# A change to a kernel

A Trainium2 kernel in raw Bass. Each change is traced through the code before it is run; then its result is given, and at the end why.

## The inputs

From the reference program:

~~~python
kernel_name = 'mk_decoder_postln_d2_seqx_r4_0fb831'
~~~

The reference program's inputs, by name, type and shape:

~~~text
x: float32 [8, 256, 256]
ctx_1024: float32 [8, 256, 256]
L0_attn_Wq: float32 [256, 256]
L0_attn_Wk: float32 [256, 256]
L0_attn_Wv: float32 [256, 256]
L0_attn_Wo: float32 [256, 256]
L0_attn_bo: float32 [256]
L0_attn_ln_g: float32 [256]
L0_attn_ln_b: float32 [256]
L0_attn_q_gamma: float32 [64]
L0_attn_k_gamma: float32 [64]
L0_xattn_wq_w: float32 [256, 1024]
L0_xattn_wq_b: float32 [1024]
L0_xattn_wk_w: float32 [256, 1024]
L0_xattn_wk_b: float32 [1024]
L0_xattn_wv_w: float32 [256, 1024]
L0_xattn_wv_b: float32 [1024]
L0_xattn_mk: float32 [1, 128, 1024]
L0_xattn_mv: float32 [1, 128, 1024]
L0_xattn_wo_w: float32 [1024, 256]
L0_xattn_wo_b: float32 [256]
L0_ffn_gamma: float32 [256]
L0_ffn_beta: float32 [256]
L0_ffn_Wr: float32 [256, 8]
L0_ffn_br: float32 [8]
L0_ffn_W1: float32 [8, 256, 1024]
L0_ffn_b1: float32 [8, 1024]
L0_ffn_W2: float32 [8, 1024, 256]
L0_ffn_b2: float32 [8, 256]
L1_attn_A_log: float32 [256, 16]
L1_attn_D: float32 [256]
L1_attn_dt_proj_w: float32 [256, 64]
L1_attn_dt_proj_b: float32 [256]
L1_attn_x_proj_w: float32 [64, 256]
L1_attn_B_proj_w: float32 [16, 256]
L1_attn_C_proj_w: float32 [16, 256]
L1_xattn_Wq: float32 [256, 256]
L1_xattn_bq: float32 [256]
L1_xattn_Wk: float32 [256, 256]
L1_xattn_bk: float32 [256]
L1_xattn_Wv: float32 [256, 256]
L1_xattn_bv: float32 [256]
L1_xattn_Wo: float32 [256, 256]
L1_xattn_bo: float32 [256]
L1_ffn_Wg: float32 [256, 8]
L1_ffn_Wu: float32 [8, 256, 512]
L1_ffn_Wd: float32 [8, 512, 256]
L1_ffn_W1: float32 [256, 512]
L1_ffn_W2: float32 [512, 256]
~~~

## The kernel

This version passes the check below. Parts that the changes do not touch are left out, as marked.

~~~python
import concourse.bass as bass
from concourse import mybir
from contextlib import ExitStack
ALU = mybir.AluOpType
ACT = mybir.ActivationFunctionType
AX = mybir.AxisListType
TOP_K = 2
SLOTS = 256
LN_EPS = 1e-5
RMS_EPS = 1e-8
SCALE = 64 ** -0.5
DT_MIN, DT_MAX = 0.001, 0.1
def attention_layers(nc, sems, x_in, ctx_in, x, empty, w):
    fp32, fp32r = mybir.dt.float32, mybir.dt.float32r
    B, S, D = x_in.shape
    HX, MEM = 16, w["mvx"].shape[0]
    P0, PX = 2, HX // 2
    ND, KD = S // 128, D // 128
# ... lines 19 to 28 left out
    with ctx:
        def sb(n, shape, dt=fp32):
            return ctx.enter_context(nc.sbuf_tensor(f"a_{n}", shape, dt))
        def sem(n):
            sems.append(nc.alloc_semaphore(f"a_{n}"))
            return sems[-1]
# ... lines 35 to 54 left out
        xT = pair_of("xT", [128, KD, S])
# ... lines 56 to 63 left out
        xn = sb("xn", [128, ND, D])
# ... lines 65 to 72 left out
        ident = sb("ident", [128, 128])
# ... lines 74 to 84 left out
        ps = [ctx.enter_context(nc.psum_tensor(f"a_ps{n}", [128, 512], fp32)) for n in range(8)]
# ... lines 86 to 219 left out
        with nc.Block() as block:
# ... lines 221 to 254 left out
            def _(pool):
                nc.gpsimd.memset(ident[:], 0.0).then_inc(s_gc, 1)
# ... lines 257 to 270 left out
                def low_rows(b):
                    pool.wait_ge(high, HIGH["xnT", b] + 1)
                    nc.gpsimd.tensor_tensor(xT[1][:], xnf[:], xT[0][:], ALU.subtract).then_inc(xT_low, 1)
# ... lines 274 to 302 left out
            def _(act):
# ... lines 304 to 307 left out
                def drain(kind, b):
# ... lines 309 to 333 left out
                    elif kind == "x1T":
                        nc.scalar.copy(xT[0][:], by_kd(bank[:])).then_inc(high, 1)
# ... lines 336 to 360 left out
                for v in range(FIRST, END):
# ... lines 362 to 368 left out
                    if m is not None:
                        act.wait_ge(o_raw, m + 1)
                        dst = oTs[0][:, m % P0, :] if m < SELF_PAIRS else oT[0][:, m % PX, :]
                        nc.scalar.copy(dst, ps[BANK["pv", m]][:, 0:S]).then_inc(o_high, 1)
# ... lines 373 to 386 left out
            def _(dve):
# ... lines 388 to 402 left out
                def low_part(kind, b):
# ... lines 404 to 413 left out
                    elif kind == "x1T":
                        nc.vector.tensor_tensor(xT[1][:], by_kd(bank[:]), xT[0][:], ALU.subtract).then_inc(x1_low, 1)
# ... lines 416 to 451 left out
                for v in range(FIRST, END):
# ... lines 453 to 462 left out
                    if m is not None:
                        dve.wait_ge(o_high, m + 1)
                        parts = [t_[:, m % P0, :] for t_ in oTs] if m < SELF_PAIRS else [t_[:, m % PX, :] for t_ in oT]
                        nc.vector.tensor_tensor(parts[1], ps[BANK["pv", m]][:, 0:S], parts[0], ALU.subtract).then_inc(o_split, 1)
# ... lines 467 to 654 left out
def moe_layer(nc, block, sems, name, x, x_out, ready, arrivals, carried, early_loads, w_router, b_router, ln_rows, w_up, b_up, w_down, b_down, table, results, act, shared, renorm):
    fp32, fp32r, i32, u32 = mybir.dt.float32, mybir.dt.float32r, mybir.dt.int32, mybir.dt.uint32
    D = x.shape[2]
    T = x.shape[1] * 128
    F = w_up.shape[3]
    E = w_router.shape[1]
    KD, FT, TT = D // 128, F // 128, T // 128
# ... lines 662 to 668 left out
    assert 2 * DOUBLES + SINGLES == HALVES and DOUBLES >= SINGLES
    ORDER = list(range(TILES_ROUTED))
    assert TILES_SHARED % 2 == 0 and KD == 2 and FT % 4 == 0
    AHEAD = 3 if FT > 4 else 2
    X_STEP = FT - 2
    assert X_STEP > FT - 1 - AHEAD and (shared or 3 < FT - AHEAD)
    GROUP = 4
    GROUPS = TT // GROUP
    ENDS = (0, 2, 5, TT // 2, TT // 2 + 3, TT - 2, TT)
    PARTS = [slice(a, b) for a, b in zip(ENDS, ENDS[1:])]
    LAST = len(PARTS) - 1
    PAIRS = 2 * TT
# ... lines 681 to 701 left out
    assert parts_of(TILES - SINGLES) == 1 and parts_of(TILES - SINGLES - 1) == 2
# ... lines 703 to 706 left out
    assert TILES_SHARED % Y_BUFS == 0
    def rows_ready(eng):
        for of, count in ready:
            eng.wait_ge(of, count)
    ctx = ExitStack()
    with ctx:
        def sb(n, shape, dt=fp32):
            return ctx.enter_context(nc.sbuf_tensor(f"{name}_{n}", shape, dt))
        def sem(n):
# ... lines 716 to 724 stand in the diff
        br = sb("br", [128, E])
        ident = carried["ident"] if shared else sb("ident", [128, 128])
# ... lines 727 to 736 left out
        prob = carried["logits"] if shared else sb("prob", [128, TT, E])
# ... lines 738 to 745 left out
        slot_hi = sb("slot_hi", [128, PAIRS])
        slot_lo = sb("slot_lo", [128, PAIRS])
        digits = sb("digits", [128, PAIRS, 2, COLS], fp32r)
# ... lines 749 to 765 left out
        slot_i = sb("slot_i", [128, 2, PAIRS], i32)
# ... lines 767 to 773 left out
        xT = sb("xT", [128, 2, 2, KD, SLOTS], fp32r)
        if arrivals is None:
            w1 = [carried["up"]] + [sb(f"w1_{b}", [128, KD, F])[:] for b in range(1, W_BUFS)]
            w2 = [carried["down"]] + [sb(f"w2_{b}", [128, FT, D])[:] for b in range(1, W_BUFS)]
# ... lines 778 to 782 left out
        w1s = [carried["up_parts"] if shared and b == 0 else [sb(f"w1s{b}{h}", [128, KD, F], fp32r)[:] for h in range(2)] for b in range(W_SETS)]
        w2s = [carried["down_parts"] if shared and b == 0 else [sb(f"w2s{b}{h}", [128, FT, D], fp32r)[:] for h in range(2)] for b in range(W_SETS)]
# ... lines 785 to 808 left out
        ps = [ctx.enter_context(nc.psum_tensor(f"{name}_ps{n}", [128, 512], fp32)) for n in range(8)]
# ... lines 810 to 838 left out
        s_rows = [sem(f"s_rows{n}") for n in range(2)]; s_router = sem("s_router"); s_bias = sem("s_bias"); s_ident = sem("s_ident"); s_gconst = sem("s_gconst"); s_centred = sem("s_centred"); s_scaled = sem("s_scaled"); s_inverse = sem("s_inverse")
        s_xn = sem("s_xn"); s_tr = sem("s_tr"); s_ev = sem("s_ev"); s_logit = sem("s_logit")
        s_soft = sem("s_soft"); s_exp = sem("s_exp"); s_hot = sem("s_hot"); s_cnt = sem("s_cnt")
        s_te = sem("s_te"); s_stored = [sem(f"s_stored{g}") for g in range(GROUPS)]; s_dve = sem("s_dve")
# ... lines 843 to 851 left out
        y_copied = sem("y_copied")
        s_wt = sem("s_wt"); s_by_number = sem("s_by_number"); s_low_hot = sem("s_low_hot"); s_numbers = sem("s_numbers"); s_from = sem("s_from"); s_by_weight = sem("s_by_weight"); s_weights = sem("s_weights"); s_pool = sem("s_pool"); weighted = sem("weighted"); landed = [sem(f"landed{b}") for b in range(Y_BUFS)]; b1_loaded = [sem(f"b1_loaded{b}") for b in range(B_BUFS)]
# ... lines 854 to 860 left out
        def _(sp):
            rows_ready(sp)
            if ln_rows is not None:
                for n in range(2):
                    sp.dma_start(bcast[:, n, :], ln_rows[n].partition_broadcast(128)).then_inc(s_rows[n], 16)
# ... lines 866 to 896 left out
            for g in range(GROUPS):
                t = slice(g * GROUP, (g + 1) * GROUP)
                if ln_rows is not None:
                    sp.wait_ge(s_xn, (g + 1) * GROUP)
                sp.dma_start(by_token[:, t, :], x[:, t, :] if ln_rows is None else xn_group(g)).then_inc(s_stored[g], 16)
# ... lines 902 to 916 left out
            for of, count in last_landed:
                sp.wait_ge(of, count)
# ... lines 919 to 933 left out
        def _(pool):
            rows_ready(pool)
            if not shared:
                nc.gpsimd.memset(ident[:], 0.0).then_inc(s_ident, 1)
# ... lines 938 to 993 left out
            def scatter_rows(j):
                q, b = j - TILES_SHARED, j % Y_BUFS
                pool.wait_ge(y_copied, q + 3)
# ... lines 997 to 999 left out
            if ln_rows is not None:
                pool.wait_ge(s_rows[1], 16)
                for t in range(TT):
                    pool.wait_ge(s_scaled, t + 1)
                    nc.gpsimd.tensor_tensor(xn_of(t), xn_of(t), bcast[:, 1, :], ALU.add).then_inc(s_xn, 1)
            for g in range(GROUPS):
                pool.wait_ge(s_stored[g], 16)
# ... lines 1007 to 1029 left out
        def _(act_e):
            rows_ready(act_e)
            def take_root(cols, count):
                act_e.wait_ge(s_var, count)
# ... lines 1034 to 1045 left out
            def scale_row(t):
                if t % GROUP == 0:
                    act_e.wait_ge(s_inverse, t // GROUP + 1)
                act_e.wait_ge(s_centred, t + 1)
                nc.scalar.activation(xn_of(t), xn_of(t), ACT.Copy, scale=rstd[:, t:t + 1]).then_inc(s_scaled, 1)
            for g in range(GROUPS if not shared else 0):
# ... lines 1052 to 1055 left out
                for t in range(g * GROUP, (g + 1) * GROUP):
                    act_e.wait_ge(s_tr, t + 1)
# ... lines 1058 to 1067 left out
            if shared:
                for n in range(2):
                    act_e.wait_ge(s_tr, n + 1)
# ... lines 1071 to 1100 left out
            def result(j):
# ... lines 1102 to 1105 left out
                if q == 0:
                    act_e.wait_ge(weighted, 1)
                for s in range(parts_of(j)):
                    last = nc.scalar.activation(yrow[:, b, s, :], ps_y[j % 2][:, s, :], ACT.Copy, scale=row_w[:, half_at(j) + s:half_at(j) + s + 1])
                last.then_inc(y_copied, 1)
            def split_x_high(j):
                act_e.wait_ge(xT_raw, j + 3)
                view = ps_t[:, 0:KD * SLOTS].rearrange("p (k n) -> p k n", k=KD)
                if parts_of(j) == 2:
                    nc.scalar.copy(xT[:, j % 2, 0], view).then_inc(xT_high, 1)
                else:
                    nc.scalar.copy(xT_whole[:, j % 2], view[:, :, 0:128]).then_inc(xT_split, 1)
            act_e.sem_inc(y_copied, 2)
# ... lines 1119 to 1141 left out
            if arrivals is None:
                for n, part in enumerate(PARTS):
                    take_root(part, (GROUPS if ln_rows is not None else 0) + n + 1)
                    if n < LAST:
# ... lines 1146 to 1149 left out
                act_e.wait_ge(s_norm, LAST)
        @block.vector
        def _(dve):
# ... lines 1153 to 1175 left out
            for g in range(GROUPS):
                if b_down is not None and g == 1:
                    dve.wait_ge(s_ctb, 32)
# ... lines 1179 to 1187 stand in the diff
                        nc.vector.scalar_tensor_tensor(xn_of(t), x[:, t, :], mv[:, t, 0:1], bcast[:, 0, :], ALU.subtract, ALU.mult).then_inc(s_centred, 1)
                    inverse_root(slice(g * GROUP, (g + 1) * GROUP), s_inverse)
            def softmax_scores():
# ... lines 1191 to 1196 left out
                else:
                    dve.wait_ge(s_logit, 2)
                    dve.wait_ge(*carried["logits_in"])
                    link(nc.vector.tensor_copy(prob[:, TT - GROUP:TT, :], logits[:, TT - GROUP:TT, :]))
# ... lines 1201 to 1288 left out
            def low_digits(c):
                n = slice(c * PAIRS // 4, (c + 1) * PAIRS // 4)
                nc.vector.tensor_tensor(low_hot[:, n, :], iota_lo[:].unsqueeze(1).to_broadcast([128, PAIRS // 4, 128]),
                                        slot_lo[:, n].unsqueeze(2).to_broadcast([128, PAIRS // 4, 128]), ALU.is_equal).then_inc(s_low_hot, 1)
# ... lines 1293 to 1297 left out
            def weights_of_slots():
                dve.wait_ge(s_weights, 1)
                nc.vector.tensor_reduce(row_w[:], ps_wt.rearrange("p v n -> p n v"), AX.X, ALU.add).then_inc(weighted, 1)
# ... lines 1301 to 1341 left out
            def add_constant(t):
                if t == 0:
                    dve.wait_ge(s_ctr, 1)
                dve.wait_ge(s_double, t // GROUP + 1)
                nc.vector.scalar_tensor_tensor(x[:, t, :], ps_ct, wsum[:, t:t + 1], x[:, t, :], ALU.mult, ALU.add).then_inc(s_sum, 1)
            def split_x(j):
# ... lines 1348 to 1350 left out
                nc.vector.tensor_tensor(xT[:, b, 1], view, xT[:, b, 0], ALU.subtract).then_inc(xT_split, 1)
            def add_shared(j):
                rows_of = x[:, 2 * j:2 * j + 2, :]
                dve.wait_ge(h_used, j * FT + FT + FT + 1)
                if j % 2 == 0:
                    dve.wait_ge(s_stored[2 * j // GROUP], 16)
# ... lines 1357 to 1394 left out
            if shared:
                dve.wait_ge(carried["low"], FT)
            dve.sem_inc(w_low_pool, lows_to(-1 + shared, FT - 1, False))
            dve.sem_inc(w_low_dve, lows_to(-1 + shared, FT - 1, True))
            if not shared:
# ... lines 1400 to 1408 left out
                tile_experts()
                ranks()
                slot_numbers()
# ... lines 1412 to 1417 stand in the diff
            if shared:
                split_x(0)
                softmax_scores()
# ... lines 1421 to 1456 left out
            if arrivals is None:
# ... lines 1458 to 1464 left out
                inverse_root(PARTS[LAST])
                for t in range(PARTS[LAST].start, TT):
# ... lines 1467 to 1470 left out
        def _(pe):
# ... lines 1472 to 1474 left out
            if shared:
                pe.wait_ge(carried["ident_made"], 2)
            else:
                pe.wait_ge(s_ident, 2)
            def constant(e):
                pe.wait_ge(s_ctp, 1)
                pe.wait_ge(s_ctw[e % CT_RING], (e // CT_RING + 1) * 16)
                for ft in range(FT):
                    c = slice(ft % 4 * 32, ft % 4 * 32 + 32)
                    last = nc.tensor.matmul(ps_ct[c, :], b1_all[:, e, ft:ft + 1].to_broadcast([128, 32]), ct_w[e % CT_RING][:, ft, :],
                                            start=(e == 0 and ft < 4), stop=(e == E - 1 and ft >= FT - 4))
                last.then_inc(s_ctm, 1)
            def router_logits(t):
                pe.wait_ge(s_ev, t + 1)
                if t == 0:
                    pe.wait_ge(s_router, 16)
                for k in range(KD):
# ... lines 1492 to 1497 stand in the diff
                if t >= 2:
                    pe.wait_ge(s_ev, t - 1)
                for k in range(KD):
                    last = nc.tensor.transpose(ps_h[t % 2][:, k * 128:(k + 1) * 128], (x[:, t, :] if ln_rows is None else xn_of(t))[:, k * 128:(k + 1) * 128], ident[:])
                last.then_inc(s_tr, 1)
# ... lines 1503 to 1506 left out
            def last_columns(n):
                for k in range(KD):
                    for s in range(2):
                        last = nc.tensor.transpose(ps_h[2 + n][:, k * 256 + s * 128:k * 256 + s * 128 + 128], x[:, TT - GROUP + 2 * n + s, k * 128:k * 128 + 128], ident[:])
                last.then_inc(s_tr, 1)
            def last_logits(n):
                pe.wait_ge(s_ev, n + 1)
                for s in range(2):
                    t = TT - GROUP + 2 * n + s
# ... lines 1516 to 1525 left out
            def numbers_of_slots():
                pe.wait_ge(s_by_number, 1)
                for n in range(PAIRS):
                    if n % (PAIRS // 4) == 0:
                        pe.wait_ge(s_low_hot, n // (PAIRS // 4) + 1)
                    last = nc.tensor.matmul(ps_id, low_hot[:, n, :], digits[:, n, 0, :], start=(n == 0), stop=(n == PAIRS - 1))
# ... lines 1532 to 1536 left out
            def weights_by_slot():
                pe.wait_ge(s_by_weight, 1)
                for n in range(PAIRS):
                    last = nc.tensor.matmul(ps_wt, low_hot[:, n, :], digits[:, n, :, :], start=(n == 0), stop=(n == PAIRS - 1))
# ... lines 1541 to 1552 stand in the diff
                if routed(j):
                    pe.wait_ge(xrow_loaded[b], transfers(j, 2))
                pe.wait_ge(xT_split, j + 2)
                for k in range(KD):
                    for s in range(parts_of(j)):
                        row = xrow[:, b, s, k * 128:(k + 1) * 128] if routed(j) else x[:, 2 * j + s, k * 128:(k + 1) * 128]
                        last = nc.tensor.transpose(ps_t[:, k * SLOTS + s * 128:k * SLOTS + (s + 1) * 128], row, ident[:])
                last.then_inc(xT_raw, 1)
            def up(j, ft):
# ... lines 1562 to 1572 left out
                for k in range(KD):
                    if parts_of(j) == 1:
                        last = nc.tensor.matmul(ps_hid[ft % RING][:, 0:128], arrived(number)[0][:, k, of], xT_whole[:, j % 2, k, :], start=(k == 0), stop=(k == KD - 1))
                    else:
                        for wp, xp in ((0, 0), (1, 0), (0, 1)):
                            last = nc.tensor.matmul(ps_hid[ft % RING], w1s[wb][wp][:, k, of], xT[:, j % 2, xp, k, :],
                                                    start=(k == 0 and wp == 0 and xp == 0), stop=(k == KD - 1 and xp == 1))
                last.then_inc(h_raw, 1)
            def down(j, ft):
                number, half, wb = weights_of(j)
                if ft == 0 and j >= 2:
                    if routed(j - 2):
                        pe.wait_ge(y_copied, j - 2 - TILES_SHARED + 3)
# ... lines 1586 to 1599 left out
                                                w2s[wb][wp][:, ft, :], start=(ft == 0 and s == 0 and hp == 0 and wp == 0),
                                                stop=(ft == FT - 1 and wp == 1 and s == parts_of(j) - 1))
                last.then_inc(h_used, 1)
# ... lines 1603 to 1608 stand in the diff
                transposes(1)
            else:
                transposes(0)
# ... lines 1612 to 1631 left out
def state_space_and_linear_layers(nc, block, sems, used_sems, x, arrivals, carried, early, S, w, ctx_in, lw):
    fp32 = mybir.dt.float32
    TT, D = x.shape[1:]
    T, KD = TT * 128, D // 128
    N = w["a_log"].shape[2]
    R = w["dt_w"].shape[0]
    W = 512
    CH, NB, TC = T // W, W // S, W // 128
    UNITS = CH * N
    H_RING, HC_RING, BC_RING, I_RING, LAG, PERIOD = 4, 4, 5, 3, 2, 7
    assert KD == 2 and N == 16 and R == 64 and W % S == 0 and TC == 4
    arrived_rows, arrived_parts, arrived_sems = arrivals
    assert arrived_parts == [slice(0, 2), slice(2, 4)] + [slice(c * TC, c * TC + TC) for c in range(1, CH)]
    LAST = CH - 1
    early, last_landed = early
    proj, dtw, dtb, dskip, neg_a, early_loaded = early["proj"], early["dtw"], early["dtb"], early["dskip"], early["neg_a"], early["done"]
    def experts_done(eng):
        for of, count in last_landed:
            eng.wait_ge(of, count)
    ctx = ExitStack()
    with ctx:
        def sb(n, shape, dt=fp32):
            return ctx.enter_context(nc.sbuf_tensor(f"s_{n}", shape, dt))
        def sem(n):
            sems.append(nc.alloc_semaphore(f"s_{n}"))
            return sems[-1]
        xT = sb("xT", [128, KD, 2 * W])
        delta = sb("delta", [128, KD, 2 * W])
        dx = sb("dx", [128, KD, 2 * W])
        ident = sb("ident", [128, 128])
        diag = sb("diag", [128, KD, 128])
        rbc = sb("rbc", [128, 2 * W])
        inp = sb("inp", [128, I_RING, KD * W])
        h = sb("h", [128, H_RING, KD * W])
        hc = sb("hc", [128, HC_RING, KD * W])
        bc_rows = sb("bc_rows", [128, BC_RING, 2, W])
        ysum = sb("ysum", [128, 2, KD * W])
# ... lines 1669 to 1694 left out
        filler = hc[:, HC_RING - 1, 0:W]
        decay_ps = [ctx.enter_context(nc.psum_tensor(f"s_dps{n}", [128, W], fp32)) for n in range(3)]
        b_ps = ctx.enter_context(nc.psum_tensor("s_bps", [128, W], fp32))
        y_ps = ctx.enter_context(nc.psum_tensor("s_yps", [128, KD * W], fp32))
        j_banks = [ctx.enter_context(nc.psum_tensor(f"s_jps{n}", [128, W], fp32)) for n in range(2)]
        halves = lambda a: a.rearrange("p (k s) -> p k s", k=KD)
        cols = lambda c: slice(c % 2 * W, (c % 2 + 1) * W)
        after_first = lambda a: a.rearrange("p (b s) -> p b s", b=NB)[:, :, 1:S]
        ON_POOL = 3
        SUM_AT, STATS_M_AT, ROOT_M_AT, NORM_M_AT = {3: (0, 2, 4, 6), 4: (12, 14, 18, 22)}, {3: 9, 4: 24}, {3: 11, 4: 27}, {3: 13, 4: 29}
        AHEAD_JOBS = {1: "T0", 2: "T1", 3: "R", 4: "D0", 5: "D1"}
# ... lines 1706 to 1716 stand in the diff
            return ([f"{AHEAD_JOBS[n]}.{c + 1}"] if n in AHEAD_JOBS and c + 1 < CH else []) + ([f"{BEHIND_JOBS[n]}.{c - 1}"] if n in BEHIND_JOBS and c >= 1 else [])
        SEQS, ND = T // S, S // 128
        LINEAR_JOBS = {0: (("Lc", 1), ("LcT", 0)), 1: (("Lk", 0),), 2: (("LM", 1),), 3: (("Lv", 0),), 4: (("LW", 1),), 5: (("Lb", 1),), 6: (("LkR", 0),)}
        assert PERIOD * (SEQS + 1) < UNITS
        def linear_jobs_at(u):
            return [(job, u // PERIOD - behind) for job, behind in LINEAR_JOBS[u % PERIOD] if 0 <= u // PERIOD - behind < SEQS]
        def sequence_at(u, n):
            return u // PERIOD if u % PERIOD == n and u // PERIOD < SEQS else None
# ... lines 1725 to 1731 stand in the diff
        bank_of = lambda name: j_banks[NUMBER[name] % 2][:]
        bc_table = nc.dram_tensor("s_bc_table", (CH, N, 2, W), fp32).ap()
        bc_stored = sem("bc_stored"); bc_in = [sem(f"bc_in{r}") for r in range(BC_RING)]
        s_gc = sem("s_gc")
        m_added = sem("m_added"); m_half = sem("m_half"); m_sum = sem("m_sum"); m_stats = sem("m_stats"); m_var = sem("m_var"); m_eps = sem("m_eps"); m_root = sem("m_root"); m_mean = sem("m_mean"); m_shift = sem("m_shift"); m_norm = sem("m_norm")
        f_stats = sem("f_stats"); f_var = sem("f_var"); f_eps = sem("f_eps"); f_root = sem("f_root"); f_norm = sem("f_norm")
        j_raw = sem("j_raw"); j_act = sem("j_act"); j_dve = sem("j_dve")
# ... lines 1739 to 1745 stand in the diff
        SUMMED = lambda c: COUNT[f"Z1.{c}"]
        @block.sync
        def _(sp):
# ... lines 1749 to 1758 left out
            for c in range(CH):
                sp.wait_ge(j_act, COUNT[f"R.{c}"])
                for k in range(2):
                    sp.dma_start(bc_table[c, :, k, :], rbc[k * N:(k + 1) * N, cols(c)]).then_inc(bc_stored, 16)
                sp.wait_ge(bc_stored, 32 * c + 32)
                for n in range(N):
                    u = c * N + n
                    if u >= BC_RING:
                        sp.wait_ge(weighted, u - BC_RING + 1)
# ... lines 1768 to 1770 left out
                    if u == LOADS_AT:
                        sp.wait_ge(m_added, 2 * ON_POOL)
                        sp.wait_ge(m_sum, 2 * (len(arrived_parts) - ON_POOL))
                        for dst, src in [(carried["wr"], carried["router"])] + carried["loads"]:
                            sp.dma_start(dst, src).then_inc(carried["loaded"], 16)
        @block.gpsimd
        def _(pool):
            experts_done(pool)
            nc.gpsimd.memset(ident[:], 0.0).then_inc(s_gc, 1)
# ... lines 1780 to 1784 left out
            nc.gpsimd.affine_select(out=ident[:], in_=ident[:], compare_op=ALU.not_equal, fill=1.0, base=0,
# ... lines 1786 to 1815 left out
            def times_x(c):
                pool.wait_ge(dt_ready, c)
                pool.wait_ge(j_act, COUNT[f"T1.{c}"])
                nc.gpsimd.tensor_tensor(dx[:, :, cols(c)], delta[:, :, cols(c)], xT[:, :, cols(c)], ALU.mult).then_inc(dx_ready, 1)
# ... lines 1820 to 1839 left out
            def low_part(n):
                pool.wait_ge(carried["high"], n + 1)
                of = lambda up, down: chunk_of(n, up, down)
                nc.gpsimd.tensor_tensor(of(carried["up_parts"][1], carried["down_parts"][1]), of(carried["up"], carried["down"]),
                                        of(carried["up_parts"][0], carried["down_parts"][0]), ALU.subtract).then_inc(carried["low"], 1)
            for n in range(ON_POOL):
                arrived_root(n)
            for u in range(UNITS):
# ... lines 1848 to 1852 left out
                if u >= HC_RING:
                    pool.wait_ge(pe_summed, u - HC_RING + 1)
                nc.gpsimd.tensor_tensor(halves(hc[:, u % HC_RING, :]), halves(h[:, u % H_RING, :]),
                                        bc_rows[:, u % BC_RING, 1, :].unsqueeze(1).to_broadcast([128, KD, W]), ALU.mult).then_inc(weighted, 1)
# ... lines 1857 to 1862 left out
                if u == IDENT_AT:
                    pool.wait_ge(m_sum, 2 * (len(arrived_parts) - ON_POOL))
                    nc.gpsimd.memset(carried["ident"], 0.0).then_inc(carried["ident_made"], 1)
                    pool.wait_ge(carried["ident_made"], 1)
                    nc.gpsimd.affine_select(out=carried["ident"], in_=carried["ident"], compare_op=ALU.not_equal, fill=1.0, base=0,
                                            pattern=[[-1, 128]], channel_multiplier=1).then_inc(carried["ident_made"], 1)
# ... lines 1869 to 1891 left out
        def _(act):
# ... lines 1893 to 1897 left out
            def columns(c, half):
                b = taken(f"T{half}.{c}")
                at = c % 2 * W + half * 256
                nc.scalar.copy(xT[:, :, at:at + 256].rearrange("p k (t s) -> p t k s", t=2),
# ... lines 1902 to 1917 left out
            def decays(u, k):
                c, n, half = u // N, u % N, 2 * u + k
                if u == 0:
                    act.wait_ge(dt_first, k + 1)
                elif half == 2 * N * c:
# ... lines 1923 to 1944 left out
            def behind(c, job):
                if job[0] == "Y":
                    rows_back(c, int(job[1]))
# ... lines 1948 to 1954 stand in the diff
                t = c * TC + half * 2
                nc.scalar.copy(x[:, t:t + 2, :], b.rearrange("p (t d) -> p t d", t=2)).then_inc(j_act, 1)
            def linear(job, b):
# ... lines 1958 to 1982 left out
            def logits(c):
                b = taken(f"H.{c}")
                if c == 0:
                    act.wait_ge(m_sum, 2 * (len(arrived_parts) - ON_POOL))
                nc.scalar.copy(carried["logits"][:, c * TC:(c + 1) * TC, :], b[:, 0:TC * E].rearrange("p (t e) -> p t e", t=TC)).then_inc(j_act, 1)
            def router(job, c):
                if job == "H":
                    logits(c)
                else:
                    router_columns(c, int(job[1]))
            def high_part(n):
                act.wait_ge(carried["loaded"], 48)
                nc.scalar.copy(chunk_of(n, carried["up_parts"][0], carried["down_parts"][0]), chunk_of(n, carried["up"], carried["down"])).then_inc(carried["high"], 1)
# ... lines 1996 to 2018 left out
            for u in range(UNITS):
                c, n = u // N, u % N
# ... lines 2021 to 2028 left out
                if c + 1 < CH:
# ... lines 2030 to 2035 left out
                if c >= 1:
                    if n == EVAC_AT:
                        total(c - 1)
                    if n in BEHIND_JOBS:
                        behind(c - 1, BEHIND_JOBS[n])
# ... lines 2041 to 2045 left out
                for job, of in router_jobs_at(u):
                    router(job, of)
                if u in HIGH_AT:
                    high_part(HIGH_AT.index(u))
                if sequence_at(u, 3) is not None:
# ... lines 2051 to 2065 stand in the diff
                name = f"D{k}.{c}"
                dve.wait_ge(j_raw, NUMBER[name] + 1)
                nc.vector.tensor_scalar(delta[:, k, cols(c)], bank_of(name), dtb[:, k:k + 1], 20.0, ALU.add, ALU.min).then_inc(j_dve, 1)
            def first_inputs(k):
# ... lines 2070 to 2072 left out
                nc.vector.tensor_tensor(dx[:, k, cols(0)], delta[:, k, cols(0)], xT[:, k, cols(0)], ALU.mult).then_inc(dx_first, 1)
                dve.wait_ge(dx_first, k + 1)
                dve.wait_ge(b_copied, 1)
                nc.vector.tensor_tensor(inp[:, 0, k * W:(k + 1) * W], dx[:, k, cols(0)], b_ps[:], ALU.mult).then_inc(inp_ready, 1)
            def inputs(u):
                c, n = u // N, u % N
# ... lines 2079 to 2083 left out
                nc.vector.tensor_tensor(halves(inp[:, u % I_RING, :]), dx[:, :, cols(c)], b_ps[:].unsqueeze(1).to_broadcast([128, KD, W]), ALU.mult).then_inc(inp_ready, 1)
            def row_statistics(c, z):
                dve.wait_ge(j_act, COUNT[f"Y1.{c}"]) if z == "y" else dve.wait_ge(j_dve, SUMMED(c))
# ... lines 2087 to 2125 left out
            def last_statistics(i):
                z, half = "yz"[i // 2], i % 2
                if z == "y":
                    dve.wait_ge(j_act, COUNT[f"Y{half}.{LAST}"])
                    dve.wait_ge(s_shift["y"], LAST)
                else:
                    dve.wait_ge(j_dve, COUNT[f"Z{half}.{LAST}"])
                    dve.wait_ge(s_shift["z"], LAST)
# ... lines 2134 to 2171 left out
            for u in range(UNITS):
# ... lines 2173 to 2183 left out
                if u >= H_RING:
                    dve.wait_ge(weighted, u - H_RING + 1)
                for k in range(KD):
                    dve.wait_ge(inp_ready, u + 2 if u >= 1 else k + 1)
                    dve.wait_ge(decayed, 2 * u + k + 1)
                    of = slice(k * W, (k + 1) * W)
# ... lines 2190 to 2207 left out
            attended(LAST, 0)
            last_statistics(2)
            attended(LAST, 1)
# ... lines 2211 to 2214 left out
        def _(pe):
            def start(name):
                j = NUMBER[name]
                if j >= 2:
                    before = JOBS[j - 2]
# ... lines 2220 to 2224 left out
            def columns(c, half):
                bank = start(f"T{half}.{c}")
                pe.wait_ge(m_norm, half + 1 if c == 0 else c + 2)
                for t in range(2):
                    for k in range(KD):
                        at = t * 256 + k * 128
                        last = nc.tensor.transpose(bank[:, at:at + 128], x[:, c * TC + half * 2 + t, k * 128:k * 128 + 128], ident[:])
                last.then_inc(j_raw, 1)
            def projected(c):
                bank = start(f"R.{c}")
                pe.wait_ge(j_act, COUNT[f"T1.{c}"])
                for k in range(KD):
                    last = nc.tensor.matmul(bank, proj[:, k, :], xT[:, k, cols(c)], start=(k == 0), stop=(k == KD - 1))
# ... lines 2238 to 2240 left out
                pe.wait_ge(j_act, COUNT[f"R.{c}"])
                nc.tensor.matmul(bank, dtw[:, k * 128:k * 128 + 128], rbc[:, cols(c)], start=True, stop=True).then_inc(j_raw, 1)
            def accumulate(u):
# ... lines 2244 to 2257 stand in the diff
                for t in range(2):
                    for k in range(KD):
                        at = t * 256 + k * 128
                        of = k * W + (half * 2 + t) * 128
                        last = nc.tensor.transpose(bank[:, at:at + 128], ysum[:, c % 2, of:of + 128], ident[:])
                last.then_inc(j_raw, 1)
            def columns_again(c, half):
                bank, b = start(f"X{half}.{c}"), 2 * c + half
                if c < LAST:
# ... lines 2267 to 2269 left out
                for k in range(KD):
                    for t in range(ND):
                        at = k * S + t * 128
                        last = nc.tensor.transpose(bank[:, at:at + 128], x[:, b * ND + t, k * 128:k * 128 + 128], ident[:])
# ... lines 2274 to 2281 left out
            def router_columns(c, half):
                bank, b = start(f"G{half}.{c}"), 2 * c + half
                pe.wait_ge(s_norm["z"], c + 1)
                for k in range(KD):
                    for t in range(ND):
                        at = k * S + t * 128
                        last = nc.tensor.transpose(bank[:, at:at + 128], x[:, b * ND + t, k * 128:k * 128 + 128], ident[:])
                last.then_inc(j_raw, 1)
            def logits(c):
                bank = start(f"H.{c}")
                pe.wait_ge(j_act, COUNT[f"G1.{c}"])
                pe.wait_ge(carried["loaded"], 48)
                for t in range(TC):
                    half, at = t // ND, t % ND * 128
                    for k in range(KD):
                        last = nc.tensor.matmul(bank[:, t * E:(t + 1) * E], xnT[:, half, k, at:at + 128], carried["wr"][:, k, :], start=(k == 0), stop=(k == KD - 1))
                last.then_inc(j_raw, 1)
            def router(job, c):
                if job == "H":
                    logits(c)
                else:
                    router_columns(c, int(job[1]))
            def behind(c, job):
                {"Y": rows_back, "X": columns_again, "Z": attended}[job[0]](c, int(job[1]))
            def linear(job, b):
                bank = start(f"{job}.{b}")
                if job == "LcT":
                    pe.wait_ge(cx_in[b % 2], 16 * (b // 2) + 16)
                    for k in range(KD):
                        for t in range(ND):
                            at = k * S + t * 128
                            last = nc.tensor.transpose(bank[:, at:at + 128], cx[:, b % 2, t, k * 128:k * 128 + 128], ident[:])
# ... lines 2314 to 2343 left out
                else:
                    nc.tensor.matmul(bank[:, 0:D], ident[:], lbo[:], start=True, stop=False)
# ... lines 2346 to 2348 left out
            def keep_clock(count):
                for n in range(count):
                    nc.tensor.matmul(y_ps[:, 0:W], ident[:], filler, start=True, stop=True)
            def occupy(count):
                for n in range(count):
                    nc.tensor.matmul(decay_ps[0][:, 0:D], x[:, 0, 0:128], x[:, 1, :], start=True, stop=True)
# ... lines 2355 to 2364 left out
            nc.tensor.matmul(b_ps[:], ident[:, 0:1].to_broadcast([128, 128]), rbc[:, cols(0)], start=True, stop=True).then_inc(b_copied, 1)
            steps(0, 1)
            for u in range(UNITS):
                c, n = u // N, u % N
                if u == 1:
                    pe.wait_ge(l_w, 144)
                if u == N:
# ... lines 2372 to 2374 left out
                if c + 1 < CH and n in AHEAD_JOBS:
# ... lines 2376 to 2382 left out
                if c >= 1 and n in BEHIND_JOBS:
                    behind(c - 1, BEHIND_JOBS[n])
                for job, b in linear_jobs_at(u):
                    linear(job, b)
                for job, of in router_jobs_at(u):
                    router(job, of)
            for u in range(UNITS - LAG, UNITS):
                accumulate(u)
            pe.wait_ge(scanned, 2 * UNITS)
# ... lines 2392 to 2401 stand in the diff
    fp32, fp32r = mybir.dt.float32, mybir.dt.float32r
    sb = lambda n, shape, dt=fp32: ctx.enter_context(nc.sbuf_tensor(f"carried_{n}", shape, dt))
    E, KD, F = w_router.shape[1], w_up.shape[2], w_up.shape[3]
    FT, D = w_down.shape[2], w_down.shape[3]
# ... lines 2406 to 2408 left out
    return {"up": up, "down": down, "up_parts": up_parts, "down_parts": down_parts, "ident": sb("ident", [128, 128])[:], "wr": sb("wr", [128, KD, E])[:], "logits": sb("logits", [128, TT, E])[:],
            "floats": 3 * KD * F + 3 * FT * D + 128 + KD * E + TT * E,
            "loads": [(up, w_up[E]), (down, w_down[E])], "router": w_router.rearrange("(k p) e -> p k e", p=128),
            "loaded": nc.alloc_semaphore("carried_loaded"), "high": nc.alloc_semaphore("carried_high"), "low": nc.alloc_semaphore("carried_low"),
            "ident_made": nc.alloc_semaphore("carried_ident")}
def decoder(nc, a, out):
    fp32 = mybir.dt.float32
    B, S, D = a["x"].shape
    T = B * S
# ... lines 2418 to 2429 left out
    with nc.sbuf_tensor("tokens", [128, T // 128, D], fp32) as tokens:
        attention_layers(nc, sems, a["x"], a["ctx"], tokens, tables, a)
        layer_ends()
        with nc.Block() as block:
            with ExitStack() as ctx:
                sb = lambda n, shape: ctx.enter_context(nc.sbuf_tensor(n, shape, fp32))
                with nc.sbuf_tensor("arrived", [128, T // 128, TOP_K, D], fp32) as arrived:
                    pass
                carried = carried_parts(nc, ctx, T // 128, a["up1"], a["down1"], a["wr1"])
                ctx.enter_context(nc.sbuf_tensor("rest", [128, T // 128 * TOP_K * D - carried["floats"]], fp32))
# ... lines 2440 to 2448 left out
                rows_done = state_space_and_linear_layers(nc, block, sems, expert_sems, tokens, arrivals, carried, (early, last_landed), S, a, a["ctx"], {n[2:]: t for n, t in a.items() if n.startswith("l_")})
                moe_layer(nc, block, sems, "m1", tokens, flat(out), rows_done, None, carried, None, a["wr1"], None, None, a["up1"], None, a["down1"], None,
# ... lines 2451 to 2489 left out
~~~

## The check

Each version is built for the chip and then run in the instruction-level simulator with its race detector on. The run must end, and the outputs must be finite and agree with the reference within bounds. A version can fail by a data race, a semaphore race, a deadlock, NaN or inf, wrong values, a read of memory that it has not written, or a refusal by the build. The simulator fills memory that was never written with NaN and refuses most reads of bytes that still belong to an earlier tile.

## Change 1, to the kernel above

~~~diff
--- before.py
+++ after.py
@@ -716,9 +716,11 @@
             sems.append(nc.alloc_semaphore(f"{name}_{n}"))
             return sems[-1]
         if ln_rows is not None:
-            xn_ring = sb("xn", [128, 2 * GROUP, D])
-            xn_of = lambda t: xn_ring[:, t % (2 * GROUP), :]
-            xn_group = lambda g: xn_ring[:, g % 2 * GROUP:(g % 2 + 1) * GROUP, :]
+            with nc.sbuf_tensor(f"{name}_xn", [128, TT, D], fp32) as xn:
+                pass
+            assert PAIRS * 128 == TT * D
+            xn_of = lambda t: xn[:, t, :]
+            xn_group = lambda g: xn[:, g * GROUP:(g + 1) * GROUP, :]
         low_hot = sb("low_hot", [128, PAIRS, 128], fp32r)
         bcast = sb("bcast", [128, 2, D])
         wr = carried["wr"] if shared else sb("wr", [128, KD, E])
@@ -1179,9 +1181,6 @@
                     nc.vector.tensor_scalar(b1_all[:], b1_all[:], 0.0, None, ALU.max).then_inc(s_ctp, 1)
                 if ln_rows is not None:
                     norm_stats(slice(g * GROUP, (g + 1) * GROUP))
-                    if g >= 2:
-                        dve.wait_ge(s_stored[g - 2], 16)
-                        dve.wait_ge(s_tr, (g - 1) * GROUP)
                     if g == 0:
                         dve.wait_ge(s_rows[0], 16)
                     for t in range(g * GROUP, (g + 1) * GROUP):
@@ -1412,6 +1411,9 @@
                 slot_digits()
                 high_digits()
                 numbers_by_high_digit()
+                for g in range(GROUPS):
+                    dve.wait_ge(s_stored[g], 16)
+                dve.wait_ge(s_tr, TT)
                 for c in range(4):
                     low_digits(c)
                 slot_rows()
@@ -1492,6 +1494,12 @@
                     last = nc.tensor.matmul(ps_lg[:, t * E:(t + 1) * E], xT_r[:, t % 2, k, :], wr[:, k, :],
                                             start=(k == 0), stop=(k == KD - 1))
                 last.then_inc(s_logit, 1)
+            def occupy(count):
+                for n in range(count):
+                    nc.tensor.matmul(ps[5][:, 0:D], ident[:], bcast[:, 1, :], start=True, stop=True)
+            if not shared:
+                pe.wait_ge(s_rows[1], 16)
+                occupy(4)
             for t in range(TT if not shared else 0):
                 if ln_rows is not None:
                     pe.wait_ge(s_xn, t + 1)
@@ -1541,12 +1549,17 @@
                 last.then_inc(s_weights, 1)
             if not shared:
                 constant(0)
+                occupy(12)
                 count_slots()
-                for e in range(1, 5):
+                for e in range(1, 4):
                     constant(e)
+                occupy(6)
+                constant(4)
+                occupy(8)
                 numbers_of_slots()
                 for e in range(5, E):
                     constant(e)
+                occupy(4)
                 pe.wait_ge(s_from, 1)
             def transposes(j):
                 b = j % 2
@@ -1603,6 +1616,7 @@
             if shared:
                 last_columns(0)
                 last_columns(1)
+                pe.wait_ge(*carried["logits_in"])
                 transposes(0)
                 last_logits(0)
                 last_logits(1)
@@ -1706,11 +1720,11 @@
         SOFT_AT, CLIP_AT, DX_AT = 6, 7, 10
         EVAC_AT, BEHIND_JOBS = 1, {2: "Y0", 3: "Y1", 8: "X0", 9: "X1", 10: "Z0", 11: "Z1"}
         STATS_AT, ROOT_AT, NORM_AT = {"y": 4, "z": 12}, {"y": 4, "z": 12}, {"y": 7, "z": 14}
-        ROUTER_JOBS = {15: ("G0", 1), 0: ("G1", 2), 4: ("H", 2)}
-        LOADS_AT, IDENT_AT, HIGH_AT, LOW_AT = 28, 35, (52, 53, 54, 55), (53, 54, 55, 58)
+        ROUTER_JOBS = {15: ("G0", 1), 0: ("G1", 2), 7: ("H", 2)}
+        LOADS_AT, IDENT_AT, HIGH_AT, LOW_AT = 28, 35, (52, 53, 54, 55), (53, 55, 59, 61)
         E, FT = carried["wr"].shape[2], carried["down"].shape[1]
         def router_jobs_at(u):
-            return [(job, u // N - behind) for job, behind in [ROUTER_JOBS[u % N]] if u // N >= behind] if u % N in ROUTER_JOBS else []
+            return [(job, u // N - behind) for job, behind in [ROUTER_JOBS[u % N]] if 0 <= u // N - behind < LAST - 1] if u % N in ROUTER_JOBS else []
         def chunk_of(c, up, down):
             return up[:, :, c * 128:(c + 2) * 128] if c % 2 == 0 else down[:, c - 1:c + 1, :]
         def jobs_at(c, n):
@@ -1725,7 +1739,7 @@
         JOBS = [f"{j}.0" for j in AHEAD_JOBS.values()]
         for u in range(UNITS):
             JOBS += jobs_at(u // N, u % N) + [f"{job}.{b}" for job, b in linear_jobs_at(u)] + [f"{job}.{c}" for job, c in router_jobs_at(u)]
-        JOBS += [f"Y0.{LAST}", f"Y1.{LAST}", f"G1.{LAST - 1}", f"H.{LAST - 1}"] + [f"{j}.{LAST}" for j in BEHIND_JOBS.values() if j[0] != "Y"]
+        JOBS += [f"{j}.{LAST}" for j in BEHIND_JOBS.values()] + [f"{j}.{LAST - 1}" for j in ("G0", "G1", "H")]
         NUMBER = {j: i for i, j in enumerate(JOBS)}
         on_dve = lambda j: j[0] in "DZ"
         COUNT = {j: sum(on_dve(m) == on_dve(j) for m in JOBS[:i + 1]) for j, i in NUMBER.items()}
@@ -1739,7 +1753,7 @@
         dt_exp = sem("dt_exp"); dt_soft = sem("dt_soft"); dt_first = sem("dt_first"); dx_first = sem("dx_first"); dt_ready = sem("dt_ready"); dx_ready = sem("dx_ready")
         a_exp = sem("a_exp"); a_ready = sem("a_ready"); d_ready = sem("d_ready"); diag_ready = sem("diag_ready"); cut = sem("cut")
         inp_ready = sem("inp_ready"); decayed = sem("decayed"); scanned = sem("scanned")
-        weighted = sem("weighted"); pe_summed = sem("pe_summed"); y_total = sem("y_total"); y_copied = sem("y_copied")
+        weighted = sem("weighted"); pe_summed = sem("pe_summed"); y_copied = sem("y_copied")
         l_w = sem("l_w"); cx_in = [sem("cx_in0"), sem("cx_in1")]; k_maxed = sem("k_maxed"); k_exped = sem("k_exped"); k_recip = sem("k_recip"); k_soft = sem("k_soft"); masked = sem("masked")
         b_copied = sem("b_copied"); biased_rows = sem("biased_rows")
         s_stats, s_var, s_eps, s_rstd, s_mean, s_shift, s_norm = [{z: sem(f"{n}_{z}") for z in "yz"} for n in ("stats", "var", "eps", "rstd", "mean", "shift", "norm")]
@@ -1948,7 +1962,7 @@
                 elif job[0] == "X":
                     columns_again(c, int(job[1]))
             def total(c):
-                act.wait_ge(y_total, c + 1)
+                act.wait_ge(pe_summed, N * (c + 1))
                 nc.scalar.copy(ysum[:, c % 2, :], y_ps[:]).then_inc(y_copied, 1)
             def rows_back(c, half):
                 b = taken(f"Y{half}.{c}")
@@ -2051,15 +2065,14 @@
                     exponentials(sequence_at(u, 3))
                 if sequence_at(u, 5) is not None:
                     softmax(sequence_at(u, 5))
-            act.wait_ge(y_total, CH)
+            act.wait_ge(pe_summed, N * CH)
             for half in range(2):
                 of = slice(half * S, half * S + S)
                 nc.scalar.copy(halves(ysum[:, LAST % 2, :])[:, :, of], halves(y_ps[:])[:, :, of]).then_inc(y_copied, 1)
             for job in BEHIND_JOBS.values():
                 behind(LAST, job)
-                if job == "Y1":
-                    router("G1", LAST - 1)
-                    router("H", LAST - 1)
+            for job in ("G0", "G1", "H"):
+                router(job, LAST - 1)
         @block.vector
         def _(dve):
             def biased(c, k):
@@ -2244,14 +2257,13 @@
                 c, n = u // N, u % N
                 if n == 0 and c >= 1:
                     pe.wait_ge(y_copied, c)
+                if n == N - 1:
+                    for k in range(KD):
+                        nc.tensor.matmul(y_ps[:, k * W:(k + 1) * W], diag[:, k, :], xT[:, k, cols(c)], start=False, stop=False)
                 pe.wait_ge(weighted, u + 1)
                 for k in range(KD):
-                    last = nc.tensor.matmul(y_ps[:, k * W:(k + 1) * W], ident[:], hc[:, u % HC_RING, k * W:(k + 1) * W], start=(n == 0), stop=False)
+                    last = nc.tensor.matmul(y_ps[:, k * W:(k + 1) * W], ident[:], hc[:, u % HC_RING, k * W:(k + 1) * W], start=(n == 0), stop=(n == N - 1))
                 last.then_inc(pe_summed, 1)
-                if n == N - 1:
-                    for k in range(KD):
-                        last = nc.tensor.matmul(y_ps[:, k * W:(k + 1) * W], diag[:, k, :], xT[:, k, cols(c)], start=False, stop=True)
-                    last.then_inc(y_total, 1)
             def rows_back(c, half):
                 bank = start(f"Y{half}.{c}")
                 pe.wait_ge(y_copied, c + 1 + half * (c == LAST))
@@ -2392,10 +2404,12 @@
             for job in BEHIND_JOBS.values():
                 behind(CH - 1, job)
                 if job == "Y1":
-                    router("G1", LAST - 1)
-                    router("H", LAST - 1)
-                    occupy(2)
-            occupy(9)
+                    occupy(6)
+            router("G0", LAST - 1)
+            router("G1", LAST - 1)
+            occupy(1)
+            router("H", LAST - 1)
+            occupy(1)
     carried["logits_in"] = (j_act, COUNT[f"H.{LAST - 1}"])
     return [(f_norm, 4)]
 def carried_parts(nc, ctx, TT, w_up, w_down, w_router):
~~~

### Trace

1. The hunks in order.
 - Setup of `moe_layer`: an eight-tile ring becomes `xn` [128, TT, D], freed at once, so `low_hot` takes its bytes.
 - DVE norm loop: the ring waits on `s_stored` and `s_tr` go.
 - DVE before `low_digits`: waits on all `s_stored[g]` and on `s_tr` TT.
 - PE: `occupy` matmuls into `ps[5]`, in four further places too.
 - PE shared start: a wait on `carried["logits_in"]` before `transposes(0)`.
 - `ROUTER_JOBS`, `LOW_AT`, `router_jobs_at`, the `JOBS` tail: H moves from 4 to 7, and G0/G1/H of chunk 2 go last.
 - `y_total` disappears; ACT waits on `pe_summed`; `diag` matmuls move ahead of the last `hc` matmuls.
 - ACT and PE tails follow the new job order, with `occupy` counts changed.

2. Sizes. HIGH_AT reaches 55, LOW_AT reaches 61, and four parts equal FT, which fits CH=4, N=16, UNITS=64, T=2048, TT=16, PAIRS=32, D=256, S=256. The assert is 32*128=4096=16*256, so it holds. `xn` is 16 KiB per partition and so is `low_hot`. The ring of 8 KiB is gone, so the space falls. `fp32` is bound on the first line of `moe_layer`.

3. Can `low_hot` be written while `xn` is live? Users of `xn` are DVE (`s_centred`), ACT (`s_scaled`), Pool (`s_xn`), the stores and the PE transposes. Each store of group g waits for `s_xn` at (g+1)*4, so `s_stored[0..3]` at 16 proves the three engines' work and the reads by DMA. The Trainium skill on DMA says that only the full 16 means that a transfer is finished, and each group has its own semaphore. `s_tr` 16 is the increment on the sixteenth tile's last transpose. Both precede `low_digits(0)`, and no later read of `xn` is printed. This closes.

4. Do the removed ring waits matter? Slot t is now written by DVE once, for t=0, 8 and 15 alike, so no reuse exists. Could the new waits hang? SP stores need only `s_xn`; PE needs `s_xn` and `s_ev`. Neither needs `low_hot`. In the shared layer `s_tr` reaches only 2 by `last_columns`, but the new waits sit at the indentation of the `if not shared:` body with `tile_experts()`. The lines between that header and the calls are left out; read as printed it is the unshared branch.

5. `occupy` in the first expert layer: stationary `ident` (fp32) after `s_ident` 2, moving `bcast[:, 1, :]` (fp32, 256 columns) after `s_rows[1]` 16. The output is one half bank. The operands are legal and written. Which views use `ps[5]` during constants and slot numbering is in left-out lines, so no clash can be shown.

6. Accumulation: at n=15 the order is diag k=0,1 with start=False, then hc k=0,1 with stop=True. The banks were started at n=0, so the values add as before. The increment of `pe_summed` on the last matmul covers diag as well, since the Trainium skill on TensorE says matmuls complete in program order. ACT's `total(0)` waits for 16 and PE's accumulate(16) waits for `y_copied` 1, so ACT's read precedes the next write. At the end ACT waits for 64 = 16*4. The read of `xT` by diag is earlier than before, so the reuse of its columns is no worse.

7. Job lists. With `0 <= u//16 - behind < 2`: G0.0 at u=31, G1.0 at 32, H.0 at 39, G0.1 at 47, G1.1 at 48, H.1 at 55. The tail is Y0, Y1, X0, X1, Z0, Z1 of chunk 3, then G0.2, G1.2, H.2. ACT runs the behind jobs and then G0, G1, H; PE has the same order with dummy matmuls between. Both loops call `router_jobs_at`. The count is 5+15+18+64+6+9=117, so H.2 is number 116, in `j_banks[0]`; G0.2 is 114 and G1.2 is 115.

8. Does `xnT` get overwritten early? ACT writes G0.1 after `j_raw` passes its number, which lies after H.0 on PE; likewise G0.2 after H.1. Closed by PE order.

9. LOW_AT: Pool waits at 53, 55, 59, 61 for high 1 to 4, made by ACT at 52 to 55. Each is produced no later than its consumer's step, and all are below 64. DVE later waits for low 4. No cycle shows.

10. PE's `occupy` writes `decay_ps[0]` after `scanned` reaches 128, so the last decay readers are finished. Its operands `x[:, 0]` and `x[:, 1]` were final long before.

11. Handover to m1. ACT's copy of H.2 now comes after Z1.3, so `f_norm` 4 no longer covers it. Does m1's PE overwrite that bank? PSUM order gives decay 0-2, b 3, y 4-5, j 6-7, so H.2 lies in bank 6. The wait `pe.wait_ge(*carried["logits_in"])` (`j_act` at COUNT of H.2) closes `transposes(0)`. `last_columns` writes `ps_h[2]` and `ps_h[3]` before it; their banks are in left-out lines.

12. SBUF at the same handover: PE reads `s_ident` and `xnT` for G0.2 to H.2 while Pool and SP in m1 need only `f_norm` 4. `s_ident` starts 24 KiB into the layer's space, where m1 has `low_hot` (16 KiB), `bcast` (2 KiB) and then mostly left-out buffers. DVE passes `split_x(0)`, needing `xT_raw`, and `logits_in` before the routing writes; ACT follows its own H.2. Whether an early Pool constant or a load of m1 lands on `s_ident` or `xnT` cannot be told from the printed lines.

13. Weighing: no printed line gives a certain failure. The riskiest new accesses are the late G0.2/G1.2/H.2 against m1's first writes. The bank side is closed by the `logits_in` wait, with the SBUF side left as the residual chance of a data race. The aliasing of `xn` is closed by `s_stored` and `s_tr`. The forecast is a pass, with a data race as the alternative.

Verdict before the run: it passes the check (chance of passing: 66 in 100).

### Result

The version passed the check. It also gave the right result on a Trainium2 chip.

## Why change 1 passed

A near version failed with a data race:

~~~text
PsumBankConflict: PSUM bank conflict (core 0): Activation READ(s_jps0) and the earlier PE WRITE(m1_ps6) both use PSUM bank 6, partitions 0-31, and nothing orders them: the earlier instruction is PE instruction #6698 and engine Activation is only synchronized with PE instructions through #6685.
Prior Instruction I-22784 :  PE Matmult out=[dt.float32@m1_ps6_set+384:[[512, 128], [1, 128]]] in=[dt.float32@carried_ident_set:[[128, 128], [1, 128]], dt.float32@tokens_set+384:[[4096, 128], [1, 128]]] start_tensor_calc=True stop_tensor_calc=True is_transpose=True tile_size=(128, 128) tile_position=(0, 0)  update:S[m1_xT_raw]++1
[cut]
~~~

From that version to this one:

~~~diff
--- before.py
+++ after.py
@@ -1617,4 +1617,5 @@
                 last_columns(0)
                 last_columns(1)
+                pe.wait_ge(*carried["logits_in"])
                 transposes(0)
                 last_logits(0)
~~~

The easiest place to break is the handover to the shared expert layer. The new job order puts `H.2` last: job 116 of 0 to 116, even, so `j_banks[0]`, which is `s_jps0`. ACT copies that bank after `Z1.3`, while the layer's start condition is only `(f_norm, 4)`, which nothing printed ties to that later copy. PE would go through `last_columns(0)`, `last_columns(1)` and on to `transposes(0)`. The kept line is `pe.wait_ge(*carried["logits_in"])`, that is `j_act` at the count of `H.2`, which increments when ACT's copy is done.

The near version lacks exactly that line. Its message names an Activation read of `s_jps0` and a PE write of `m1_ps6`, both bank 6, unordered. The write's output offset 384 is `k * SLOTS + s * 128` with k=1, s=1, and its input offset 384 is `x[:, 1, 128:256]`, so it is the fourth transpose of `transposes(0)`. The deciding rule comes from the message and the PSUM page of the Trainium skill: two engines may not be in one bank and quadrant unordered. The two `last_columns` calls stay ahead of the wait; the run reports no conflict for them.

The trace in hindsight. Step 11 decided it, with step 7's count giving bank 6. The count 5+15+18+64+6+9 = 117 holds, and so do u = 31, 32, 39, 47, 48, 55. Steps 4, 5, 11 and 12 rest partly on left-out lines: the branch of the new waits, the views of `ps[5]`, the banks of `ps_h[2]` and `ps_h[3]`, and the SBUF neighbours of `s_ident` and `xnT`. The simulator's pass settles those doubts for the race detector. The chip run shows right values, not that every order is enforced.

To carry over. When a change moves a PSUM reader to the end of one layer, check which bank its job number gives and whether the next layer's first PE write to that bank waits for this reader, not just for the layer's older completion semaphore.
